# A change to a kernel

A Trainium2 kernel in Tile for eight cores. Each change is traced through the code before it is run; then its result is given, and at the end why.

## The inputs

From the reference program:

~~~python
kernel_name = 'mk_xattn_seq_d1_seqx_r4_2646a0'
~~~

The reference program's inputs, by name, type and shape, before any split over the cores:

~~~text
x: bfloat16 [2, 1024, 256]
ctx_1024: bfloat16 [2, 77, 256]
L0_xattn_sa_wq: bfloat16 [256, 256]
L0_xattn_sa_bq: bfloat16 [256]
L0_xattn_sa_wk: bfloat16 [256, 256]
L0_xattn_sa_bk: bfloat16 [256]
L0_xattn_sa_wv: bfloat16 [256, 256]
L0_xattn_sa_bv: bfloat16 [256]
L0_xattn_sa_wo: bfloat16 [256, 256]
L0_xattn_sa_bo: bfloat16 [256]
L0_xattn_ca_wq: bfloat16 [256, 256]
L0_xattn_ca_bq: bfloat16 [256]
L0_xattn_ca_wk: bfloat16 [256, 256]
L0_xattn_ca_bk: bfloat16 [256]
L0_xattn_ca_wv: bfloat16 [256, 256]
L0_xattn_ca_bv: bfloat16 [256]
L0_xattn_ca_wo: bfloat16 [256, 256]
L0_xattn_ca_bo: bfloat16 [256]
L0_xattn_ln1_g: bfloat16 [256]
L0_xattn_ln1_b: bfloat16 [256]
L0_xattn_ln2_g: bfloat16 [256]
L0_xattn_ln2_b: bfloat16 [256]
L0_xattn_ln3_g: bfloat16 [256]
L0_xattn_ln3_b: bfloat16 [256]
L0_xattn_router_w: bfloat16 [256, 8]
L0_xattn_router_b: bfloat16 [8]
L0_xattn_e_w1: bfloat16 [8, 256, 1024]
L0_xattn_e_b1: bfloat16 [8, 1024]
L0_xattn_e_w2: bfloat16 [8, 1024, 256]
L0_xattn_e_b2: bfloat16 [8, 256]
~~~

## The kernel

This version passes the check below. Lines that stand in the diff are not repeated here, as marked.

~~~python
import numpy as np
import ml_dtypes
import concourse.bass as bass
import concourse.tile as tile
from concourse import mybir
BF = mybir.dt.bfloat16
F32 = mybir.dt.float32
U32 = mybir.dt.uint32
AF = mybir.ActivationFunctionType
ALU = mybir.AluOpType
D, H, HD, FF, E = 256, 16, 16, 1024, 8
SK = 77
CAP = 64
NEG = -1.0e30
def input_shard_spec():
    return {
        "x": ("core_a", None, None),
        "ctx_1024": ("core_a", None, None),
    }
def _tables():
    p = np.arange(128)
    cols = {}
    cols["i32"] = (p[:, None] == np.arange(32)[None, :]).astype(np.float32)
    cols["tri"] = (p[:, None] < p[None, :]).astype(np.float32) + 128.0 * np.eye(128)
    cols["iota"] = np.tile(128 + np.arange(CAP)[None, :], (128, 1))
    ind = np.zeros((128, 8, CAP))
    for f in range(8):
        ind[f, f, :] = 1.0
    cols["ind"] = ind.reshape(128, 8 * CAP)
    cols["mask8"] = np.where(p[:, None] // 16 == np.arange(8)[None, :], 0.25, 0.0)
    off, parts, o = {}, [], 0
    for k, v in cols.items():
        off[k] = (o, o + v.shape[1])
        o += v.shape[1]
        parts.append(v)
    tab = np.concatenate(parts, axis=1).astype(ml_dtypes.bfloat16)
    k = np.arange(128)
    msk = np.stack(
        [
            np.where((p[:, None] < 32) & (k[None, :] > 4 * p[:, None] + r), NEG, 0.0)
            for r in range(4)
        ]
    ).astype(ml_dtypes.bfloat16)
    return tab, off, msk, np.eye(128).astype(ml_dtypes.bfloat16)
def kernel(tc, ins, outs):
    nc = tc.nc
    I = {k.replace("L0_xattn_", ""): v[tuple(slice(None) for _ in v.shape)] for k, v in ins.items()}
    out = outs[0][:, :, :]
    tab_np, off, msk_np, id_np = _tables()
# ... lines 50 to 67 stand in the diff
        r_pe = nc.tensor.partition_id() % 4
# ... lines 69 to 82 stand in the diff
            i = CN.index(name)
            with nc.allow_non_contiguous_dma(reason="small bias columns"):
                eng.dma_start(out=cols[:, 2 * i : 2 * i + 2], in_=I[name].rearrange("(k p) -> p k", p=128))
# ... lines 86 to 157 stand in the diff
        wu = pbig()
        for i in range(6):
            nc.tensor.matmul(wu[:, i % 2, :], zer[:, 0:128], zer[:], start=True, stop=True)
        xT = S([128, 2, 1024], name="xT")
# ... lines 162 to 232 stand in the diff
            on = S([128, H, HD], name="on" + nm)
# ... lines 234 to 258 stand in the diff
            mv, rstd = ln_stats(y[:], nm)
            z = S([128, D], name="z" + nm)
# ... lines 261 to 272 stand in the diff
            xn = S([128, D], name="xn" + nm)
            nc.gpsimd.tensor_tensor(xn[:], xg[:], b, ALU.add)
            return xn
        def cross(t, zT):
            nm = f"c{t}"
            q2 = S([128, 2, 128], name="q2" + nm)
            ps = psm([128, 2, 128])
            for m in range(2):
                for k in range(2):
# ... lines 282 to 287 stand in the diff
                for a in range(8):
                    nc.tensor.matmul(Sp[0:SK, a // 4, (a % 4) * 128 : (a % 4 + 1) * 128], K2[:, m, a, :], q2[:, m, :], start=True, stop=True)
# ... lines 290 to 300 stand in the diff
            for k in range(2):
                nc.tensor.matmul(ps[:], zT[:, k, :], F["rw"][:, k, :], start=(k == 0), stop=(k == 1))
            lg = S([128, E], F32, name="lg" + nm)
            nc.vector.tensor_tensor(lg[:], ps[:], F["rb"][:], ALU.add)
            mx = S([128, E], F32, name="mx" + nm)
# ... lines 306 to 311 stand in the diff
            for h in range(2):
# ... lines 313 to 318 stand in the diff
                cs = slice(256 * h, 256 * h + 256)
                for k in range(2):
# ... lines 321 to 330 stand in the diff
            nc.vector.tensor_scalar(den[:], th[:], -1.0, 1.0, ALU.mult, ALU.add)
            rd = S([128, E], F32, name="rd" + nm)
# ... lines 333 to 390 stand in the diff
                cc.remote_dma_broadcast_einops(ev[:], yo[:], remote_sem=recv, repeat="R p f -> S p R f")
# ... lines 392 to 464 stand in the diff
~~~

## The check

Each version is built for the chip and then run in the instruction-level simulator with its race detector on. The run must end, and the outputs must be finite and agree with the reference within bounds. A version can fail by a data race, a semaphore race, a deadlock, NaN or inf, wrong values, a read of memory that it has not written, or a refusal by the build. The simulator fills memory that was never written with NaN and refuses most reads of bytes that still belong to an earlier tile. Tile gives a tile its slot at its first write; tiles of one tag take their slots in the order in which the code first writes them, while other ready work may be reordered; a deadlock over slots is found when the kernel is built. The race detector takes semaphore waits and drains, with what follows from them, as order. Queue order serves between TensorE's matmuls and transposes, except in the row-tile case below; on another engine it does not order a compute instruction's write after an earlier compute instruction's read, whatever the distance. It also counts as data races, when nothing orders them, two engines on one PSUM bank and 32-partition quadrant, reads included; two matmuls from different row tiles of one tiling mode into one bank and quadrant; and two Pool instructions in which different Q7 cores both read or both write the same 16 partitions, the cores being counted from each operand's start partition. A wait on an engine's compute instruction covers its earlier compute instructions. Most reads of SBUF or PSUM bytes last written under another tensor's name are refused, padding included.

## Change 1, to the kernel above

~~~diff
--- before.py
+++ after.py
@@ -50,18 +50,21 @@
     tab_d = nc.inline_tensor(tab_np, name="ctab")
     msk_d = nc.inline_tensor(msk_np, name="cmask")
     id_d = nc.inline_tensor(id_np, name="cident")
+    ET = mybir.EngineType
     psS_cm = tc.psum_pool(name="psS", bufs=2)
     with (
         tc.sbuf_pool(name="sb", bufs=1) as sb,
         tc.psum_pool(name="psC", bufs=1) as psC,
+        tc.manual_schedule(engines={ET.PE, ET.Activation, ET.DVE, ET.Pool, ET.SP}),
     ):
         psS = psS_cm.__enter__()
-        def S(shape, dt=BF, name=None):
-            return sb.tile(shape, dt, name=name, tag=name)
+        st, F, W, R = {}, {}, {}, {}
+        def S(shape, dt=BF, name=None, bufs=None):
+            return sb.tile(shape, dt, name=name, tag=name, bufs=bufs)
         def pbig(dt=F32, shape=(128, 2, 512)):
             return psS.tile(list(shape), dt, name="big", tag="big")
-        def pcb():
-            return psC.tile([128, 2, 512], F32, name="cb", tag="cb")
+        def pcb(dt=F32, shape=(128, 2, 512)):
+            return psC.tile(list(shape), dt, name="cb", tag="cb")
         def psm(shape, dt=F32):
             return psC.tile(shape, dt, name="sm", tag="sm")
         r_act = nc.scalar.partition_id() % 4
@@ -69,14 +72,14 @@
         x = I["x"][0]
         x_sb = S([128, 8, D], name="x_sb")
         xv = x.rearrange("(j p) d -> p j d", p=128)
+        identt = S([128, 128], name="ident")
+        ident = identt[:]
         nc.sync.dma_start(out=x_sb[:, 0:4, :], in_=xv[:, 0:4, :])
-        identt = S([128, 128], name="ident")
         nc.scalar.dma_start(out=identt[:], in_=id_d[:, :])
-        ident = identt[:]
         def loadw(eng, name):
             t = S([128, 2, D], name=name)
             eng.dma_start(out=t[:], in_=I[name].rearrange("(k p) n -> p k n", p=128))
-            return t
+            W[name] = t
         cols = S([128, 16], name="cols")
         CN = ["sa_bq", "sa_bk", "ca_bq", "ca_bk", "ln1_g", "ln1_b", "ln2_g", "ln2_b"]
         def loadcol(eng, name):
@@ -86,72 +89,74 @@
         def loadrow(eng, name, n=D):
             t = S([128, n], name=name + "_r")
             eng.dma_start(out=t[:], in_=I[name].unsqueeze(0).broadcast_to([128, n]))
-            return t
-        W, R = {}, {}
-        W["sa_wk"] = loadw(nc.sync, "sa_wk")
-        W["sa_wq"] = loadw(nc.scalar, "sa_wq")
+            R[name] = t
+        loadw(nc.scalar, "sa_wq")
+        loadw(nc.sync, "sa_wk")
+        loadcol(nc.gpsimd, "sa_bq")
         loadcol(nc.gpsimd, "sa_bk")
-        loadcol(nc.gpsimd, "sa_bq")
         tab = S([128, tab_np.shape[1]], name="tab")
-        nc.sync.dma_start(out=tab[:], in_=tab_d[:, :])
         def T(k):
             return tab[:, off[k][0] : off[k][1]]
+        zer = S([128, 512], name="zer")
+        nc.vector.memset(zer[:], 0.0)
+        dum = S([128, 1], F32, name="dum")
+        nc.scalar.activation(dum[:], zer[:, 0:1], AF.Exp)
+        nc.sync.dma_start(out=tab[:], in_=tab_d[:, :])
         mskt = S([128, 128], name="mskt")
         nc.scalar.dma_start(out=mskt[:], in_=msk_d[bass.ds(r_act, 1)][0])
-        W["sa_wv"] = loadw(nc.sync, "sa_wv")
-        R["sa_bv"] = loadrow(nc.gpsimd, "sa_bv")
         nc.sync.dma_start(out=x_sb[:, 4:8, :], in_=xv[:, 4:8, :])
+        loadw(nc.sync, "sa_wv")
+        loadrow(nc.gpsimd, "sa_bv")
         xq = S([128, 2, D], name="xq")
         xqv = x.rearrange("(t p r) d -> r p t d", r=4, t=2)
         nc.scalar.dma_start(out=xq[:], in_=xqv[bass.ds(r_act, 1)][0])
-        W["sa_wo"] = loadw(nc.sync, "sa_wo")
+        loadw(nc.sync, "sa_wo")
         ctx_sb = S([SK, D], name="ctx_sb")
         nc.sync.dma_start(out=ctx_sb[:], in_=I["ctx_1024"][0])
         for n in ["ca_wk", "ca_wv", "ca_wq", "ca_wo"]:
-            W[n] = loadw(nc.sync, n)
-        R["sa_bo"] = loadrow(nc.gpsimd, "sa_bo")
+            loadw(nc.sync, n)
+        V = S([128, 8, H, 17], name="V")
+        V2 = S([SK, H, 17], name="V2")
+        mhalf = S([128, 1], F32, name="mhalf")
+        nc.gpsimd.memset(mhalf[:], -0.5)
+        nc.gpsimd.memset(V[:, :, :, 16:17], 1.0)
+        nc.gpsimd.memset(V2[:, :, 16:17], 1.0)
+        loadrow(nc.gpsimd, "sa_bo")
         for n in ["ca_bk", "ca_bq", "ln1_g", "ln1_b", "ln2_g", "ln2_b"]:
             loadcol(nc.gpsimd, n)
         for n in ["ca_bv", "ln1_g", "ln1_b", "ca_bo", "ln2_g", "ln2_b", "ln3_g", "ln3_b"]:
-            R[n] = loadrow(nc.gpsimd, n)
+            loadrow(nc.gpsimd, n)
         rw = S([128, 2, E], name="rw")
         nc.sync.dma_start(out=rw[:], in_=I["router_w"].rearrange("(k p) n -> p k n", p=128))
-        R["router_b"] = loadrow(nc.sync, "router_b", E)
+        loadrow(nc.sync, "router_b", E)
+        b1s = S([64, 128], name="b1s")
+        nc.sync.dma_start(out=b1s[:], in_=I["e_b1"].rearrange("e (f p) -> (e f) p", p=128))
         w1, w2 = [], []
         for c in range(4):
             a = S([128, 2, 2, FF], name=f"w1_{c}")
             nc.sync.dma_start(out=a[:], in_=I["e_w1"][2 * c : 2 * c + 2].rearrange("e (k p) f -> p e k f", p=128))
             w1.append(a)
-        b1t = S([128, E, 128], name="b1t")
-        nc.vector.memset(b1t[:], 0.0)
-        nc.sync.dma_start(out=b1t[0:8, :, :], in_=I["e_b1"].rearrange("e (f p) -> f e p", p=128))
+        b2t = S([128, 4, D], name="b2t")
+        b2v = I["e_b2"].rearrange("(c h) d -> h c d", h=2)
+        for hh in range(2):
+            nc.sync.dma_start(out=b2t[64 * hh : 64 * hh + 64], in_=b2v[hh].unsqueeze(0).broadcast_to([64, 4, D]))
         for c in range(4):
             b = S([128, 2, 8, D], name=f"w2_{c}")
             nc.sync.dma_start(out=b[:], in_=I["e_w2"][2 * c : 2 * c + 2].rearrange("e (f p) d -> p e f d", p=128))
             w2.append(b)
-        b2t = S([128, 4, D], name="b2t")
-        b2v = I["e_b2"].rearrange("(c h) d -> h c d", h=2)
-        for hh in range(2):
-            nc.sync.dma_start(out=b2t[64 * hh : 64 * hh + 64], in_=b2v[hh].unsqueeze(0).broadcast_to([64, 4, D]))
-        zer = S([128, 512], name="zer")
-        nc.vector.memset(zer[:], 0.0)
-        mhalf = S([128, 1], F32, name="mhalf")
-        nc.gpsimd.memset(mhalf[:], -0.5)
-        V = S([128, 8, H, 17], name="V")
-        nc.gpsimd.memset(V[:, :, :, 16:17], 1.0)
-        V2 = S([SK, H, 17], name="V2")
-        nc.gpsimd.memset(V2[:, :, 16:17], 1.0)
         Pd = {}
-        for d in range(4):
+        for d in range(2):
             for m in range(2):
                 P = S([128, 8, 128], name=f"P{d}_{m}")
                 if d > 0:
-                    nc.gpsimd.memset(P[:, :, 0 : 32 * d], 0.0)
+                    nc.vector.memset(P[:, :, 0 : 32 * d], 0.0)
                 Pd[d, m] = P
+        for d in range(2, 4):
+            P = S([128, 16, 128], name=f"P{d}")
+            nc.vector.memset(P[:, :, 0 : 32 * d], 0.0)
+            Pd[d] = P
         colf = S([128, 16], F32, name="colf")
         mask8 = S([128, 8], F32, name="mask8")
-        nc.vector.tensor_copy(colf[:, 0:4], cols[:, 0:4])
-        nc.vector.tensor_copy(mask8[:], T("mask8"))
         def C(name, k):
             i = 2 * CN.index(name) + k
             return colf[:, i : i + 1]
@@ -162,71 +167,103 @@
         KT = S([128, 2, 1024], name="KT")
         QZ = S([128, 2, 2, 8, 128], name="QZ")
         Qs = S([128, 2, 2, 128], name="Qs")
-        bvb = R["sa_bv"][:].rearrange("p (h e) -> p h e", h=H)
-        def keys_half(hh):
-            ps = pbig(BF, (128, 2, 1024))
+        def x_transpose(hh, ps):
             for k in range(2):
                 for j in range(4):
                     nc.tensor.transpose(ps[:, k, j * 128 : (j + 1) * 128], x_sb[:, 4 * hh + j, k * 128 : (k + 1) * 128], ident)
+                sl = slice(hh * 512, hh * 512 + 512)
+                if k == 0 or hh == 1:
+                    nc.vector.tensor_copy(xT[:, k, sl], ps[:, k, 0:512])
+                else:
+                    nc.scalar.copy(xT[:, k, sl], ps[:, k, 0:512])
+        def key_mm(hh, m, pk):
             sl = slice(hh * 512, hh * 512 + 512)
-            nc.vector.tensor_copy(xT[:, 0, sl], ps[:, 0, 0:512])
-            nc.scalar.copy(xT[:, 1, sl], ps[:, 1, 0:512])
-            pk = pbig()
+            for k in range(2):
+                nc.tensor.matmul(pk[:, m, :], W["sa_wk"][:, k, m * 128 : (m + 1) * 128], xT[:, k, sl], start=(k == 0), stop=(k == 1))
+        def key_ev(hh, m, pk):
+            sl = slice(hh * 512, hh * 512 + 512)
+            if hh == 0:
+                nc.scalar.activation(KT[:, m, sl], pk[:, m, :], AF.Identity, bias=C("sa_bk", m))
+            else:
+                nc.vector.tensor_scalar(KT[:, m, sl], pk[:, m, :], C("sa_bk", m), None, ALU.add)
+        def query_mm(t):
+            ps = psm([128, 2, 128])
             for m in range(2):
                 for k in range(2):
-                    nc.tensor.matmul(pk[:, m, :], W["sa_wk"][:, k, m * 128 : (m + 1) * 128], xT[:, k, sl], start=(k == 0), stop=(k == 1))
-            for m in range(2):
-                nc.scalar.activation(KT[:, m, sl], pk[:, m, :], AF.Identity, bias=C("sa_bk", m))
-        def queries(t):
-            xTr = [xT[:, k, t * 512 : (t + 1) * 512].rearrange("p (q r) -> p r q", r=4)[:, bass.ds(r_pe, 1), :] for k in range(2)]
-            for m in range(2):
-                ps = psm([128, 1, 128])
-                for k in range(2):
-                    nc.tensor.matmul(ps[:], W["sa_wq"][:, k, m * 128 : (m + 1) * 128], xTr[k], start=(k == 0), stop=(k == 1))
-                nc.vector.tensor_scalar(Qs[:, m, t, :], ps[:, 0, :], C("sa_bq", m), None, ALU.add)
-                for a in range(8):
-                    nc.vector.tensor_scalar(QZ[:, m, t, a, :], Qs[:, m, t, :], mask8[:, a : a + 1], None, ALU.mult)
+                    xTr = xT[:, k, t * 512 : (t + 1) * 512].rearrange("p (q r) -> p r q", r=4)[:, bass.ds(r_pe, 1), :]
+                    nc.tensor.matmul(ps[:, m : m + 1, :], W["sa_wq"][:, k, m * 128 : (m + 1) * 128], xTr, start=(k == 0), stop=(k == 1))
+            return ps
+        def query_ev(t, m, ps):
+            nc.vector.tensor_scalar(Qs[:, m, t, :], ps[:, m, :], C("sa_bq", m), None, ALU.add)
+        def query_mask(t, m, eng):
+            for a in range(8):
+                if eng is nc.gpsimd:
+                    eng.tensor_scalar(QZ[:, m, t, a, :], Qs[:, m, t, :], mask8[:, a : a + 1], 1.0, ALU.mult, ALU.mult)
+                else:
+                    eng.tensor_scalar(QZ[:, m, t, a, :], Qs[:, m, t, :], mask8[:, a : a + 1], None, ALU.mult)
         def values(kb2):
             ps = pcb()
             for u in range(2):
                 kb = kb2 * 2 + u
                 for k in range(2):
                     nc.tensor.matmul(ps[:, u, 0:256], xT[:, k, kb * 128 : (kb + 1) * 128], W["sa_wv"][:, k, :], start=(k == 0), stop=(k == 1))
+            bvb = R["sa_bv"][:].rearrange("p (h e) -> p h e", h=H)
             for u in range(2):
                 nc.vector.tensor_tensor(V[:, kb2 * 2 + u, :, 0:16], ps[:, u, 0:256].rearrange("p (h e) -> p h e", h=H), bvb, ALU.add)
-        keys_half(0)
-        queries(0)
-        values(0)
-        values(1)
-        def attn(t, part):
-            if part == 0:
-                acc = psS.tile([128, H, 17], F32, name="acc", tag="acc", bufs=1)
-                nc.tensor.matmul(acc[:], zer[:, 0:128], zer[:, 0:272].rearrange("p (h e) -> p h e", h=H), start=True, stop=False, skip_group_check=True)
-                st["acc", t] = acc
-                kbs = range(0, 4)
-            else:
-                acc = st["acc", t]
-                kbs = range(4, 8)
+        def attn(t):
+            acc = psS.tile([128, H, 17], F32, name="acc", tag="acc", bufs=1)
+            st["acc", t] = acc
             nkb = 4 * t + 4
-            for kb in kbs:
+            groups = []
+            for kb in range(0, nkb):
                 d = kb - 4 * t
+                if d < 2:
+                    groups += [(kb, d, (0,)), (kb, d, (1,))]
+                else:
+                    groups.append((kb, d, (0, 1)))
+            if t == 1:
+                groups = [g for g in groups if g[0] < 4 and g[2] == (0,)] + [g for g in groups if g[0] < 4 and g[2] == (1,)] + groups[8:]
+            def scores(g):
+                kb, d, ms = g
                 n = 128 if d < 0 else 128 - 32 * d
-                for m in range(2):
-                    Sp = pbig()
+                Sp = pbig()
+                i32 = T("i32").unsqueeze(1)
+                if len(ms) == 1:
+                    m = ms[0]
                     for b in range(2):
                         o = Sp[:, b, 0 : 4 * n].rearrange("p (a q) -> p a q", a=4)
                         nc.tensor.matmul(o, KT[:, m, kb * 128 : (kb + 1) * 128], QZ[:, m, t, 4 * b : 4 * b + 4, 128 - n :], start=True, stop=(d < 0))
                         if d >= 0:
-                            i32 = T("i32").unsqueeze(1).broadcast_to([128, 4, 32])
-                            nc.tensor.matmul(o[:, :, 0:32], mskt[:], i32, start=False, stop=True)
+                            nc.tensor.matmul(o[:, :, 0:32], mskt[:], i32.broadcast_to([128, 4, 32]), start=False, stop=True)
+                    src = Sp[:, :, 0 : 4 * n].rearrange("p b (a q) -> p b a q", q=n)
                     P = Pd[d, m] if d >= 0 else S([128, 8, 128], name=f"Pf{kb % 2}_{m}")
-                    nc.scalar.activation(
-                        P[:, :, 128 - n :].rearrange("p (b a) q -> p b a q", b=2),
-                        Sp[:, :, 0 : 4 * n].rearrange("p b (a q) -> p b a q", q=n),
-                        AF.Exp,
-                    )
+                    dst = P[:, :, 128 - n :].rearrange("p (b a) q -> p b a q", b=2)
+                else:
+                    for m in ms:
+                        o = Sp[:, m, 0 : 8 * n].rearrange("p (a q) -> p a q", a=8)
+                        nc.tensor.matmul(o, KT[:, m, kb * 128 : (kb + 1) * 128], QZ[:, m, t, :, 128 - n :], start=True, stop=False)
+                        nc.tensor.matmul(o[:, :, 0:32], mskt[:], i32.broadcast_to([128, 8, 32]), start=False, stop=True)
+                    src = Sp[:, :, 0 : 8 * n].rearrange("p b (a q) -> p b a q", q=n)
+                    P = Pd[d]
+                    dst = P[:, :, 128 - n :].rearrange("p (b a) q -> p b a q", b=2)
+                nc.scalar.activation(dst, src, AF.Exp)
+                return P
+            def pv(g, P):
+                kb, d, ms = g
+                for i, m in enumerate(ms):
                     for a in range(8):
-                        nc.tensor.matmul(acc[:, m * 8 + a, :], P[:, a, :], V[:, kb, m * 8 + a, :], start=False, stop=(kb == nkb - 1), skip_group_check=True)
+                        nc.tensor.matmul(acc[:, m * 8 + a, :], P[:, i * 8 + a, :], V[:, kb, m * 8 + a, :], start=False, stop=(kb == nkb - 1), skip_group_check=True)
+            def cost(g):
+                n = 128 if g[1] < 0 else 128 - 32 * g[1]
+                return (8 * len(g[2]) * n + 61) / 1200.0 + 0.01
+            Ps = [scores(groups[0]), scores(groups[1])]
+            nc.tensor.matmul(acc[:], zer[:, 0:128], zer[:, 0:272].rearrange("p (h e) -> p h e", h=H), start=True, stop=False, skip_group_check=True)
+            yield cost(groups[0]) + 0.3
+            for i, g in enumerate(groups):
+                if i + 2 < len(groups):
+                    Ps.append(scores(groups[i + 2]))
+                pv(g, Ps[i])
+                yield cost(groups[min(i + 1, len(groups) - 1)])
         def norm_proj(acc, wo, res, nm):
             rs = S([128, H], F32, name="rs" + nm)
             nc.vector.reciprocal(rs[:], acc[:, :, 16])
@@ -234,25 +271,27 @@
             for k in range(2):
                 hs = slice(8 * k, 8 * k + 8)
                 nc.vector.tensor_tensor(on[:, hs, :], acc[:, hs, 0:16], rs[:, hs].unsqueeze(2).broadcast_to([128, 8, HD]), ALU.mult)
+            yield 0.9
             ps = psm([128, 2, 128], BF)
             onf = on[:].rearrange("p h e -> p (h e)")
             for k in range(2):
                 nc.tensor.transpose(ps[:, k, :], onf[:, k * 128 : (k + 1) * 128], ident)
             oT = S([128, 2, 128], name="oT" + nm)
             nc.vector.tensor_copy(oT[:], ps[:])
+            yield 0.7
             pw = psm([128, D])
             nc.tensor.matmul(pw[:], ident, res, start=True, stop=False)
             for k in range(2):
                 nc.tensor.matmul(pw[:], oT[:, k, :], wo[:, k, :], start=False, stop=(k == 1))
-            return pw
+            st["pw"] = pw
         def ln_stats(y, nm):
-            st = S([128, 6], F32, name="st" + nm)
-            nc.vector.bn_stats(st[:], y)
+            s6 = S([128, 6], F32, name="st" + nm)
+            nc.vector.bn_stats(s6[:], y)
             mv = S([128, 2], F32, name="mv" + nm)
-            nc.vector.bn_aggr(mv[:], st[:])
+            nc.vector.bn_aggr(mv[:], s6[:])
+            rstd = S([128, 1], F32, name="rstd" + nm)
             ve = S([128, 1], F32, name="ve" + nm)
             nc.vector.tensor_scalar(ve[:], mv[:, 1:2], 1e-5, None, ALU.add)
-            rstd = S([128, 1], F32, name="rstd" + nm)
             nc.gpsimd.tensor_tensor(rstd[:], ve[:], mhalf[:], ALU.pow)
             return mv, rstd
         def ln_z(y, nm):
@@ -261,12 +300,13 @@
             for k in range(2):
                 ks = slice(k * 128, k * 128 + 128)
                 nc.vector.tensor_scalar(z[:, ks], y[:, ks], mv[:, 0:1], rstd[:], ALU.subtract, ALU.mult)
+            yield 2.9
             ps = psm([128, 2, 128], BF)
             for k in range(2):
                 nc.tensor.transpose(ps[:, k, :], z[:, k * 128 : (k + 1) * 128], ident)
             zT = S([128, 2, 128], name="zT" + nm)
             nc.vector.tensor_copy(zT[:], ps[:])
-            return z, zT
+            st["z"] = (z, zT)
         def affine(z, g, b, nm):
             xg = S([128, D], F32, name="xg" + nm)
             nc.gpsimd.tensor_tensor(xg[:], z[:], R[g][:], ALU.mult)
@@ -282,6 +322,7 @@
                     nc.tensor.matmul(ps[:, m, :], F["wq"][:, k, m * 128 : (m + 1) * 128], zT[:, k, :], start=(k == 0), stop=(k == 1))
             for m in range(2):
                 nc.vector.tensor_scalar(q2[:, m, :], ps[:, m, :], F["bq"][:, m : m + 1], None, ALU.add)
+            yield 1.0
             P2 = []
             for m in range(2):
                 Sp = pcb()
@@ -290,11 +331,12 @@
                 P = S([SK, 8, 128], name=f"P2{t}_{m}")
                 nc.scalar.activation(P[:].rearrange("p (b a) q -> p b (a q)", b=2), Sp[0:SK], AF.Exp)
                 P2.append(P)
+                yield 1.7
             acc = psm([128, H, 17])
             for m in range(2):
                 for a in range(8):
                     nc.tensor.matmul(acc[:, m * 8 + a, :], P2[m][:, a, :], V2[:, m * 8 + a, :], start=True, stop=True)
-            return acc
+            st["acc2"] = acc
         def route(t, z, zT, x2):
             nm = f"r{t}"
             ps = psm([128, E])
@@ -306,6 +348,7 @@
             nc.vector.max(mx[:], lg[:])
             M = S([128, E], name="M" + nm)
             nc.vector.tensor_scalar(M[:], lg[:], mx[:, 1:2], None, ALU.is_ge)
+            yield 0.9
             pp = psm([128, E])
             nc.tensor.matmul(pp[:], T("tri"), M[:], start=True, stop=True)
             Sel = S([128, E, CAP], name="Sel" + nm)
@@ -313,6 +356,8 @@
                 es = slice(4 * h, 4 * h + 4)
                 nc.vector.tensor_tensor(Sel[:, es], T("iota").unsqueeze(1).broadcast_to([128, 4, CAP]), pp[:, es].unsqueeze(2).broadcast_to([128, 4, CAP]), ALU.is_equal)
             Xg = S([128, 2, E, CAP], name="Xg" + nm)
+            st["Xg", t] = Xg
+            yield 0.7
             pb = pcb()
             for h in range(2):
                 es = slice(4 * h, 4 * h + 4)
@@ -321,10 +366,13 @@
                     nc.tensor.matmul(pb[:, k, cs], z[:, k * 128 : (k + 1) * 128], Sel[:, es].rearrange("p e s -> p (e s)"), start=True, stop=True)
                 nc.vector.tensor_scalar(Xg[:, 0, es].rearrange("p e s -> p (e s)"), pb[:, 0, cs], C("ln2_g", 0), C("ln2_b", 0), ALU.mult, ALU.add)
                 nc.scalar.activation(Xg[:, 1, es].rearrange("p e s -> p (e s)"), pb[:, 1, cs], AF.Identity, bias=C("ln2_b", 1), scale=C("ln2_g", 1))
+            st["routed", t] = True
+            yield 0.6
             dm = S([128, E], F32, name="dm" + nm)
             nc.vector.tensor_scalar(dm[:], mx[:], mx[:, 0:1], None, ALU.subtract)
             th = S([128, E], F32, name="th" + nm)
             nc.scalar.activation(th[:], dm[:], AF.Tanh, scale=0.5)
+            yield 0.4
             num = S([128, E], F32, name="num" + nm)
             nc.vector.tensor_scalar(num[:], th[:], 1.0, None, ALU.add)
             den = S([128, E], F32, name="den" + nm)
@@ -333,58 +381,106 @@
             nc.vector.reciprocal(rd[:], den[:])
             ex = S([128, E], F32, name="ex" + nm)
             nc.vector.tensor_tensor(ex[:], num[:], rd[:], ALU.mult)
+            yield 0.4
             sm = S([128, 1], F32, name="sm" + nm)
             nc.vector.reduce_sum(sm[:], ex[:], axis=mybir.AxisListType.X)
             rsm = S([128, 1], F32, name="rsm" + nm)
             nc.vector.reciprocal(rsm[:], sm[:])
+            yield 0.3
             dd = S([128, 1], F32, name="dd" + nm)
             nc.vector.tensor_scalar(dd[:], ex[:, 1:2], ex[:, 0:1], rsm[:], ALU.subtract, ALU.mult)
             tt = S([128, 1], F32, name="tt" + nm)
             nc.scalar.activation(tt[:], dd[:], AF.Tanh, scale=-0.5)
-            wts = S([128, 2], F32, name="wts" + nm)
-            nc.vector.tensor_scalar(wts[:, 0:1], tt[:], 0.5, 0.5, ALU.mult, ALU.add)
-            nc.vector.tensor_scalar(wts[:, 1:2], tt[:], -0.5, 0.5, ALU.mult, ALU.add)
+            yield 0.5
+            w2nd = S([128, 1], F32, name="wts" + nm)
+            nc.vector.tensor_scalar(w2nd[:], tt[:], -0.5, 0.5, ALU.mult, ALU.add)
             f1 = S([128, E], F32, name="f1" + nm)
             nc.vector.tensor_scalar(f1[:], lg[:], mx[:, 0:1], tt[:], ALU.is_ge, ALU.mult)
             f2 = S([128, E], F32, name="f2" + nm)
-            nc.vector.scalar_tensor_tensor(f2[:], M[:], wts[:, 1:2], f1[:], ALU.mult, ALU.add)
+            nc.vector.scalar_tensor_tensor(f2[:], M[:], w2nd[:], f1[:], ALU.mult, ALU.add)
             SW = S([128, E, CAP], name="SW" + nm)
             nc.gpsimd.tensor_tensor(SW[:], Sel[:], f2[:].unsqueeze(2).broadcast_to([128, E, CAP]), ALU.mult)
+            yield 2.2
             pt = psm([128, 4, 128], BF)
             swf = SW[:].rearrange("p e s -> p (e s)")
             for c in range(4):
                 nc.tensor.transpose(pt[:, c, :], swf[:, c * 128 : (c + 1) * 128], ident)
             SWT = S([128, 4, 128], name="SWT" + nm)
             nc.vector.tensor_copy(SWT[:], pt[:])
-            return Xg, SWT
-        def moe(t, Xg, SWT, x2):
+            st["SWT", t] = SWT
+        def chain(t):
+            while "xr" not in st:
+                yield 0.2
+            yield from norm_proj(st["acc", t], W["sa_wo"], xr[:, t, :], f"a{t}")
+            yield from ln_z(st["pw"], f"l1{t}")
+            z1, z1T = st["z"]
+            while "crossready" not in st:
+                yield 0.2
+            xr2 = affine(z1, "ln1_g", F["lb"][:], f"l1{t}")
+            yield 0.4
+            yield from cross(t, z1T)
+            st["crossed", t] = True
+            yield 0.5
+            yield from norm_proj(st["acc2"], W["ca_wo"], xr2[:], f"b{t}")
+            yield from ln_z(st["pw"], f"l2{t}")
+            z2, z2T = st["z"]
+            x2 = affine(z2, "ln2_g", R["ln2_b"][:], f"l2{t}")
+            st["x2", t] = x2
+            yield 0.4
+            yield from route(t, z2, z2T, x2)
+        def moe(t):
             nm = f"m{t}"
-            py = psE.tile([128, D], F32, name="py", tag="py", bufs=1)
-            nc.tensor.matmul(py[:], ident, x2[:], start=True, stop=False, skip_group_check=True)
-            for c in range(4):
-                hT = S([128, 2, 8, CAP], name=f"hT_{c}")
-                for u in range(2):
-                    e = 2 * c + u
-                    ph = psE.tile([128, 8, CAP], F32, name="ph", tag="ph", bufs=3)
-                    nc.tensor.matmul(ph[:].rearrange("p f s -> p (f s)"), b1t[:, e, :], T("ind"), start=True, stop=False, skip_group_check=True)
-                    for f in range(8):
-                        for k in range(2):
-                            nc.tensor.matmul(ph[:, f, :], w1[c][:, u, k, f * 128 : (f + 1) * 128], Xg[:, k, e, :], start=False, stop=(k == 1), skip_group_check=True)
-                    nc.scalar.activation(hT[:, u], ph[:], AF.Gelu)
+            hT = {}
+            def up(e):
+                c, u = divmod(e, 2)
+                if u == 0:
+                    hT[c] = S([128, 2, 8, CAP], name=f"hT_{c}")
+                ph = psE.tile([128, 8, CAP], F32, name="ph", tag="ph", bufs=3)
+                for f in range(8):
+                    for k in range(2):
+                        nc.tensor.matmul(ph[:, f, :], w1[c][:, u, k, f * 128 : (f + 1) * 128], Xg[:, k, e, :], start=(k == 0), stop=(k == 1))
+                hb = S([128, 8, CAP], F32, name="hb", bufs=3)
+                nc.vector.tensor_tensor(hb[:], ph[:], F["b1"][:, e * 8 : e * 8 + 8].unsqueeze(2).broadcast_to([128, 8, CAP]), ALU.add)
+                nc.scalar.activation(hT[c][:, u], hb[:], AF.Gelu)
+            def down(c):
                 pe = psE.tile([128, D], F32, name="pe", tag="pe", bufs=1)
                 for f in range(8):
                     for u in range(2):
-                        nc.tensor.matmul(pe[64 * u : 64 * u + 64, :], hT[:, u, f, :], w2[c][:, u, f, :], start=(f == 0), stop=(f == 7), skip_group_check=True)
+                        nc.tensor.matmul(pe[64 * u : 64 * u + 64, :], hT[c][:, u, f, :], w2[c][:, u, f, :], start=(f == 0), stop=(f == 7), skip_group_check=True)
                 eo = S([128, D], name=f"eo_{c}")
                 nc.vector.tensor_tensor(eo[:], pe[:], b2t[:, c, :], ALU.add)
-                nc.tensor.matmul(py[:], SWT[:, c, :], eo[:], start=False, stop=(c == 3), skip_group_check=True)
+                return eo
+            def scatter(c, eo):
+                nc.tensor.matmul(st["py", t][:], st["SWT", t][:, c, :], eo[:], start=False, stop=(c == 3), skip_group_check=True)
+            Xg = st["Xg", t]
+            dt = 0.62
+            for e in range(4):
+                up(e)
+                yield dt
+            py = psE.tile([128, D], F32, name="py", tag="py", bufs=1)
+            st["py", t] = py
+            nc.tensor.matmul(py[:], ident, st["x2", t][:], start=True, stop=False, skip_group_check=True)
+            prev = None
+            for c in range(4):
+                eo = down(c)
+                yield 1.2
+                for e in (2 * c + 4, 2 * c + 5):
+                    if e < 8:
+                        up(e)
+                        yield dt
+                if prev is not None:
+                    scatter(*prev)
+                prev = (c, eo)
+            yield 0.3
+            scatter(*prev)
             mv, rstd = ln_stats(py[:], nm)
             t1 = S([128, D], F32, name="t1" + nm)
             nc.vector.scalar_tensor_tensor(t1[:], py[:], mv[:, 0:1], R["ln3_g"][:], ALU.subtract, ALU.mult)
             yo = S([128, D], name="yo" + nm)
             nc.vector.scalar_tensor_tensor(yo[:], t1[:], rstd[:], R["ln3_b"][:], ALU.mult, ALU.add)
-            return yo
-        def gather(t, yo):
+            st["yo", t] = yo
+        def gather(t):
+            yo = st["yo", t]
             ev = S([128, 8, D], name=f"every{t}")
             with tc.collective(replica_groups=[list(range(8))], shared_outs=[ev[:]], sems=1) as cc:
                 (recv,) = cc.sems
@@ -392,73 +488,125 @@
                 cc.wait_inc(recv, 16, acquire=[ev[:]])
             ov = out.rearrange("b (t p r) d -> t p b (r d)", t=2, r=4)[t]
             nc.sync.dma_start(out=ov, in_=ev[:].rearrange("p (b r) d -> p b (r d)", b=2))
-        st = {}
-        F = {}
-        attn(0, 0)
-        keys_half(1)
-        queries(1)
-        values(2)
-        values(3)
-        nc.vector.tensor_copy(colf[:, 4:16], cols[:, 4:16])
         xr = S([128, 2, D], name="xr")
-        for t in range(2):
-            nc.gpsimd.tensor_tensor(xr[:, t, :], xq[:, t, :], R["sa_bo"][:], ALU.add)
-        F["lb"] = S([128, D], F32, name="lb")
-        nc.gpsimd.tensor_tensor(F["lb"][:], R["ln1_b"][:], R["ca_bo"][:], ALU.add)
         ctxT = S([128, 2, SK], name="ctxT")
-        ps = psm([128, 2, 128], BF)
-        for k in range(2):
-            nc.tensor.transpose(ps[:, k, 0:SK], ctx_sb[:, k * 128 : (k + 1) * 128], ident[0:SK, 0:SK])
-        nc.vector.tensor_copy(ctxT[:], ps[:, :, 0:SK])
         K2s = S([128, 2, SK], name="K2s")
         K2 = S([128, 2, 8, SK], name="K2")
-        ps = psm([128, 2, SK])
+        def second_half():
+            values(0)
+            yield 0.8
+            values(1)
+            yield 0.8
+            x_transpose(1, pcb(BF, (128, 2, 1024)))
+            yield 0.9
+            pq = query_mm(1)
+            pk = pcb()
+            key_mm(1, 0, pk)
+            query_ev(1, 0, pq)
+            query_ev(1, 1, pq)
+            query_mask(1, 0, nc.vector)
+            query_mask(1, 1, nc.gpsimd)
+            yield 1.2
+            key_mm(1, 1, pk)
+            for m in range(2):
+                key_ev(1, m, pk)
+            yield 1.6
+            values(2)
+            yield 0.9
+            values(3)
+            yield 0.9
+            nc.vector.tensor_copy(colf[:, 4:16], cols[:, 4:16])
+            for t in range(2):
+                nc.gpsimd.tensor_tensor(xr[:, t, :], xq[:, t, :], R["sa_bo"][:], ALU.add)
+            st["xr"] = True
+            F["lb"] = S([128, D], F32, name="lb")
+            ps = pcb(BF, (128, 2, 1024))
+            for k in range(2):
+                nc.tensor.transpose(ps[:, k, 0:SK], ctx_sb[:, k * 128 : (k + 1) * 128], ident[0:SK, 0:SK])
+            nc.vector.tensor_copy(ctxT[:], ps[:, :, 0:SK])
+            yield 0.8
+            ps = pcb()
+            for m in range(2):
+                for k in range(2):
+                    nc.tensor.matmul(ps[:, m, 0:SK], W["ca_wk"][:, k, m * 128 : (m + 1) * 128], ctxT[:, k, :], start=(k == 0), stop=(k == 1))
+            for m in range(2):
+                nc.vector.tensor_scalar(K2s[:, m, :], ps[:, m, 0:SK], C("ca_bk", m), None, ALU.add)
+            for m in range(2):
+                for a in range(8):
+                    nc.gpsimd.tensor_scalar(K2[:, m, a, :], K2s[:, m, :], mask8[:, a : a + 1], 1.0, ALU.mult, ALU.mult)
+            nc.gpsimd.tensor_tensor(F["lb"][:], R["ln1_b"][:], R["ca_bo"][:], ALU.add)
+            yield 0.8
+            ps = pcb()
+            for k in range(2):
+                nc.tensor.matmul(ps[0:SK, 0, 0:D], ctxT[:, k, :], W["ca_wv"][:, k, :], start=(k == 0), stop=(k == 1))
+            nc.vector.tensor_tensor(V2[:, :, 0:16], ps[0:SK, 0, 0:D].rearrange("p (h e) -> p h e", h=H), R["ca_bv"][0:SK, :].rearrange("p (h e) -> p h e", h=H), ALU.add)
+            F["wq"] = S([128, 2, D], name="wqf")
+            F["rw"] = S([128, 2, E], name="rwf")
+            F["bq"] = S([128, 2], F32, name="bqf")
+            F["rb"] = S([128, E], F32, name="rbf")
+            for k in range(2):
+                nc.vector.tensor_scalar(F["wq"][:, k, :], W["ca_wq"][:, k, :], C("ln1_g", k), None, ALU.mult)
+                nc.vector.tensor_scalar(F["rw"][:, k, :], rw[:, k, :], C("ln2_g", k), None, ALU.mult)
+            yield 0.8
+            ps = pcb()
+            cb_ = 2 * CN.index("ln1_b")
+            for m in range(2):
+                for k in range(2):
+                    nc.tensor.matmul(ps[:, 0, m : m + 1], W["ca_wq"][:, k, m * 128 : (m + 1) * 128], cols[:, cb_ + k : cb_ + k + 1], start=(k == 0), stop=(k == 1))
+            nc.vector.tensor_tensor(F["bq"][:], ps[:, 0, 0:2], colf[:, 4:6], ALU.add)
+            cb_ = 2 * CN.index("ln2_b")
+            for k in range(2):
+                nc.tensor.matmul(ps[:, 1, 0:E], cols[:, cb_ + k : cb_ + k + 1].broadcast_to([128, 128]), rw[:, k, :], start=(k == 0), stop=(k == 1))
+            nc.vector.tensor_tensor(F["rb"][:], ps[:, 1, 0:E], R["router_b"][:], ALU.add)
+            yield 0.8
+            ps = pcb(BF, (128, 2, 1024))
+            nc.tensor.transpose(ps[:, 0, 0:64], b1s[:], ident[0:64, 0:64])
+            F["b1"] = S([128, 64], F32, name="b1c")
+            nc.vector.tensor_copy(F["b1"][:], ps[:, 0, 0:64])
+            st["crossready"] = True
+        def run(streams, until=None):
+            while streams and not (until and until()):
+                s = min(streams, key=lambda v: v[0])
+                try:
+                    s[0] += next(s[1])
+                except StopIteration:
+                    streams.remove(s)
+                    st["end", id(s[1])] = s[0]
+                    st["now"] = s[0]
+            return streams
+        ps = pbig(BF, (128, 2, 1024))
+        x_transpose(0, ps)
+        pk = pbig()
+        nc.vector.tensor_copy(colf[:, 0:4], cols[:, 0:4])
+        pq = query_mm(0)
+        query_ev(0, 0, pq)
+        query_ev(0, 1, pq)
+        nc.vector.tensor_copy(mask8[:], T("mask8"))
         for m in range(2):
-            for k in range(2):
-                nc.tensor.matmul(ps[:, m, :], W["ca_wk"][:, k, m * 128 : (m + 1) * 128], ctxT[:, k, :], start=(k == 0), stop=(k == 1))
-        for m in range(2):
-            nc.vector.tensor_scalar(K2s[:, m, :], ps[:, m, :], C("ca_bk", m), None, ALU.add)
-        for m in range(2):
-            for a in range(8):
-                nc.gpsimd.tensor_scalar(K2[:, m, a, :], K2s[:, m, :], mask8[:, a : a + 1], 1.0, ALU.mult, ALU.mult)
-        ps = psm([SK, D])
-        for k in range(2):
-            nc.tensor.matmul(ps[:], ctxT[:, k, :], W["ca_wv"][:, k, :], start=(k == 0), stop=(k == 1))
-        nc.vector.tensor_tensor(V2[:, :, 0:16], ps[:].rearrange("p (h e) -> p h e", h=H), R["ca_bv"][0:SK, :].rearrange("p (h e) -> p h e", h=H), ALU.add)
-        F["wq"] = S([128, 2, D], name="wqf")
-        F["rw"] = S([128, 2, E], name="rwf")
-        F["bq"] = S([128, 2], F32, name="bqf")
-        F["rb"] = S([128, E], F32, name="rbf")
-        for k in range(2):
-            nc.vector.tensor_scalar(F["wq"][:, k, :], W["ca_wq"][:, k, :], C("ln1_g", k), None, ALU.mult)
-            nc.vector.tensor_scalar(F["rw"][:, k, :], rw[:, k, :], C("ln2_g", k), None, ALU.mult)
-        ps = psm([128, 2, 4])
-        cb_ = 2 * CN.index("ln1_b")
-        for m in range(2):
-            for k in range(2):
-                nc.tensor.matmul(ps[:, m, 0:1], W["ca_wq"][:, k, m * 128 : (m + 1) * 128], cols[:, cb_ + k : cb_ + k + 1], start=(k == 0), stop=(k == 1))
-        nc.vector.tensor_tensor(F["bq"][:], ps[:, :, 0], colf[:, 4:6], ALU.add)
-        ps = psm([128, E])
-        cb_ = 2 * CN.index("ln2_b")
-        for k in range(2):
-            nc.tensor.matmul(ps[:], cols[:, cb_ + k : cb_ + k + 1].broadcast_to([128, 128]), rw[:, k, :], start=(k == 0), stop=(k == 1))
-        nc.vector.tensor_tensor(F["rb"][:], ps[:], R["router_b"][:], ALU.add)
-        def chain(t):
-            pw = norm_proj(st["acc", t], W["sa_wo"], xr[:, t, :], f"a{t}")
-            z1, z1T = ln_z(pw, f"l1{t}")
-            xr2 = affine(z1, "ln1_g", F["lb"][:], f"l1{t}")
-            acc2 = cross(t, z1T)
-            pw = norm_proj(acc2, W["ca_wo"], xr2[:], f"b{t}")
-            z2, z2T = ln_z(pw, f"l2{t}")
-            x2 = affine(z2, "ln2_g", R["ln2_b"][:], f"l2{t}")
-            Xg, SWT = route(t, z2, z2T, x2)
-            st["moe", t] = (Xg, SWT, x2)
-        chain(0)
-        attn(1, 0)
-        attn(1, 1)
-        chain(1)
+            key_mm(0, m, pk)
+            key_ev(0, m, pk)
+            query_mask(0, m, nc.vector)
+        a0 = attn(0)
+        sh = [0.5, second_half()]
+        ss = [[0.0, a0], sh]
+        run(ss, lambda: not any(v[1] is a0 for v in ss))
+        now = st["now"]
+        a1 = attn(1)
+        c0 = [now, chain(0)]
+        ss = [v for v in ss] + [[now, a1], c0]
+        run(ss, lambda: not any(v[1] is a1 for v in ss))
+        now = st["now"]
         psS_cm.__exit__(None, None, None)
         with tc.psum_pool(name="psE", bufs=1, reuse_waits="tile") as psE:
-            for t in range(2):
-                yo = moe(t, *st["moe", t])
-                gather(t, yo)
+            c1 = [now, chain(1)]
+            ss.append(c1)
+            run(ss, lambda: ("routed", 0) in st and ("crossed", 1) in st)
+            m0 = [c1[0], moe(0)]
+            ss.append(m0)
+            run(ss, lambda: ("yo", 0) in st)
+            gather(0)
+            run(ss, lambda: ("routed", 1) in st)
+            m1 = [c1[0], moe(1)]
+            ss.append(m1)
+            run(ss)
+            gather(1)
~~~

### Trace

1. The hunks, in order.
 - Setup: adds `tc.manual_schedule(engines={PE, Activation, DVE, Pool, SP})`, moves `st, F, W, R` up, gives `S` a `bufs`, and gives `pcb` a dtype and shape.
 - Loads: reordered. `b1t` becomes `b1s` [64,128]. `Pd` for d=2,3 becomes one [128,16,128] tile. `zer` is set earlier and a dummy Exp is added.
 - Keys, queries, values: split into `x_transpose`, `key_mm`, `key_ev`, `query_*`, using tags "big", "cb" and "sm".
 - `attn` becomes a generator with scores two groups ahead. Tag "acc" keeps bufs=1.
 - `norm_proj`, `ln_z`, `cross`, `route`, `chain` and `moe` become generators that pass values through `st`. `moe` adds bias from `F["b1"]` through `hb`, bufs=3.
 - `second_half` holds the middle work. `run` picks the stream with the least time.
 - Tail: streams a0, sh, a1, c0, c1, m0, m1. `psS` is left before `chain(1)` starts.

2. PSUM space. psS: "big" is 4 KiB a partition, two slots, so 4 banks; "acc" is 16*17*4 = 1088 bytes, so 1 bank. psC: "cb" 2 banks and "sm" 1 bank. The total is 8 of 8. A BF `pcb` of 2*1024*2 bytes is still 4 KiB. Then psE: ph 3, pe 1, py 1, that is 5, which fits where psS was. PSUM has no second bank for "acc".

3. New operands. `b1s` "(e f) p" has 64 rows; its transpose gives columns e*8+f, and `F["b1"][:, e*8 : e*8+8]` matches. The add reads one PSUM input, `ph`, and one SBUF input, so the VectorE limit of one PSUM tensor holds. The d=2 scores write 8*64 = 512 fp32 columns, exactly one bank per m. The Pool masks take SBUF only. These close.

4. Zero regions. `query_mm` finishes m=0's two matmuls before m=1's `start=True` in the same bank; the `F["bq"]` columns do likewise. By the Trainium skill's PSUM page a first matmul clears bits, not data, so finished groups keep their values. Closed.

5. The order of a0 and sh, by the yields of `run`. a0's groups: kb0 two (n=128), kb1 two (n=96), kb2 one (n=64, both m), kb3 one (n=32). Costs are 0.914, 0.914, 0.701, 0.701, 0.914, 0.488. The first yield is 1.214; the step times are then 1.21, 2.13, 2.83, 3.53, 4.44, 4.93, and it ends at 5.42. sh: values(0) at 0.5, values(1) at 1.3, x_transpose at 2.1, queries and the first keys at 3.0, the remaining keys at 4.2, values(2) at 5.8, values(3) at 6.7, the `st["xr"]` segment at 7.6.
 Is V written before a0's `pv` reads it? kb0 is read at 1.21 after values(0) at 0.5; kb2 at 4.44 after values(1) at 1.3. Closed.

6. "cb" across a yield: `pk = pcb()` in `second_half` is held from 3.0 to 4.2. The only other takers of "cb" are `cross`, which waits on "crossready", and `route`. None runs then. Closed.

7. The step at 5.42. `ss = [v for v in ss] + [[now, a1], c0]`, so the list is sh (5.8), a1 (5.42), c0 (5.42). `min` takes the first on a tie, so a1 goes first. It writes `acc = psS.tile(..., tag="acc", bufs=1)`, emits two score groups, then
 `nc.tensor.matmul(acc[:], zer[:, 0:128], ..., start=True, ...)`.
 That is the new tile's first write; it needs the one slot, still owned by `st["acc", 0]`. Who releases that slot? Its last readers are in `norm_proj`: `nc.vector.reciprocal(rs[:], acc[:, :, 16])` and the two `tensor_tensor` calls, all on DVE, issued by chain(0).

8. When does chain(0) issue them? It opens with `while "xr" not in st: yield 0.2`. At 5.42 "xr" is absent, so c0 goes to 5.62, then 5.82, and so on. sh at 5.8 runs `values(2)`: PE matmuls into "cb", then DVE `tensor_tensor(V[:, 4...])` and `V[:, 5...]`. At 6.63 a1 emits more scores and `pv` into the new acc. At 6.7 `values(3)` does the same as values(2). Only at 7.6 is `st["xr"] = True` set, and only after that does c0 emit the reads of acc 0.

9. Would the wait alone be harmless? A later read on another engine can release a slot that an earlier-emitted instruction waits for, so long as that read does not itself depend on that instruction or on work queued behind it. Here it does:
 - PE: the zeroing matmul of acc 1 waits for the release of acc 0;
 - PE: the matmuls of `values(2)` stand after it;
 - DVE: the V add of `values(2)` waits for those matmuls;
 - DVE: the `reciprocal` on acc 0 stands after that add;
 - the release of acc 0 waits for that `reciprocal`.
 The ring closes. On PE, a1's next scores and `pv` stand behind the same blocked matmul too.

10. Could the scheduler pull `values(2)` ahead of the blocked matmul, as ready work? The hunk puts PE and DVE in `manual_schedule`, and the explicit interleave by cost has sense only if each engine keeps the written order. With that order there is no escape. The old code issued `chain(0)` in full before `attn(1, 0)`, so the reads came first. If reordering were still allowed, the ring could be avoided; that leaves some doubt.

11. The "sm" slot held over `yield 0.5` after `cross`. c0 holds it from 16.92 to 17.42, while a1 ends near 18.15, so c1 has not begun. c1 holds it from 27.45 to 27.95; c0's `pt = psm(...)` falls at about 28.32. No taker comes inside either window, and `st["acc2"]` is not overwritten. Closed, though by small margins.

12. Pool exit: `psS_cm.__exit__` runs when a1 ends, and chain(1) reads `st["acc", 1]` afterwards, in its first segment. psE's tiles are written later in the code, from `moe(0)`. Whether a read of a tile after its pool has been left is accepted is not shown in the printed lines. This is a second, uncertain risk.

13. P buffers: in a1, `Pf0_0` is rewritten by the Exp for kb2, which waits for `pv` of kb0. That `pv` is emitted next on PE and does not need the new Exp. "big" with two slots waits only for an earlier Exp. Closed.

14. Weighing. Operands, banks, the "cb" and "sm" holds and the V order close. The first fault met is the single "acc" slot: acc 1's first write is placed on PE before work that DVE must finish ahead of reading acc 0. With the written order kept it occurs on every schedule, and such a slot deadlock is found at build. The late read after the pool exit ranks behind it as uncertain. The forecast is a deadlock.

Verdict before the run: it deadlocks (chance of passing: 17 in 100).

### Result

The version deadlocked.

~~~text
concourse.bass_interp.DeadlockException: Deadlock detected!
Tile acc_429 (needed by I-440, InstMatmult from kernel.py::260) is waiting for a slot of tag 'acc' (without tag= or offset=, a tile's tag is its name) of pool 'psS' (bufs=1); all of that tag's slots are held by acc_272.
If the tiles on a line above must be live at the same time, raise bufs= for their tag or give some of them another tag.
Core 0, ins I-442, InstMatmult from kernel.py::209 deadlocked waiting for instruction I-440, InstMatmult from kernel.py::260 to start in instruction I-442
Core 0, ins I-443, InstMatmult from kernel.py::209 deadlocked waiting for instruction I-442, InstMatmult from kernel.py::209 to start in instruction I-443
Core 0, ins I-444, InstMatmult from kernel.py::209 deadlocked waiting for instruction I-443, InstMatmult from kernel.py::209 to start in instruction I-444
Core 0, ins I-446, InstTensorTensor from kernel.py::212 deadlocked waiting for instruction I-443, InstMatmult from kernel.py::209 to complete in instruction I-446
Core 0, ins I-446, InstTensorTensor from kernel.py::212 deadlocked waiting for instruction I-445, InstMatmult from kernel.py::209 to complete in instruction I-446
Core 0, ins I-447, InstTensorTensor from kernel.py::212 deadlocked waiting for instruction I-446, InstTensorTensor from /op
~~~

## Trying a fix

Steps 7 to 9 found it: I-440, a1's zeroing matmul, needs the slot of acc_272; I-442 to I-444 and I-446 are `values(2)`. The acc reads must be emitted first. The `yield 0.5` and pool-exit holds are mended likewise, since an earlier c0 meets the first.

~~~diff
--- before.py
+++ after.py
@@ -273,4 +273,6 @@
                 nc.vector.tensor_tensor(on[:, hs, :], acc[:, hs, 0:16], rs[:, hs].unsqueeze(2).broadcast_to([128, 8, HD]), ALU.mult)
             yield 0.9
+            while "xr" not in st:
+                yield 0.2
             ps = psm([128, 2, 128], BF)
             onf = on[:].rearrange("p h e -> p (h e)")
@@ -410,6 +412,4 @@
             st["SWT", t] = SWT
         def chain(t):
-            while "xr" not in st:
-                yield 0.2
             yield from norm_proj(st["acc", t], W["sa_wo"], xr[:, t, :], f"a{t}")
             yield from ln_z(st["pw"], f"l1{t}")
@@ -421,5 +421,4 @@
             yield from cross(t, z1T)
             st["crossed", t] = True
-            yield 0.5
             yield from norm_proj(st["acc2"], W["ca_wo"], xr2[:], f"b{t}")
             yield from ln_z(st["pw"], f"l2{t}")
@@ -594,10 +593,11 @@
         a1 = attn(1)
         c0 = [now, chain(0)]
-        ss = [v for v in ss] + [[now, a1], c0]
+        ss = [v for v in ss] + [c0, [now, a1]]
         run(ss, lambda: not any(v[1] is a1 for v in ss))
         now = st["now"]
+        c1 = [now, chain(1)]
+        c1[0] += next(c1[1])
         psS_cm.__exit__(None, None, None)
         with tc.psum_pool(name="psE", bufs=1, reuse_waits="tile") as psE:
-            c1 = [now, chain(1)]
             ss.append(c1)
             run(ss, lambda: ("routed", 0) in st and ("crossed", 1) in st)
~~~

At 5.42 c0 wins the tie and emits all reads of acc 0 before a1's zeroing matmul; only the residual matmul waits for `xr`. With `yield 0.5` kept, c0's `pt` at 27.52 would fall inside c1's "sm" hold of 27.45 to 27.95. The reads of acc 1 now precede the pool exit. No space is added. A hidden race or value fault elsewhere in the large change remains the main risk. Chance of passing: 80 in 100.

The patched version passed the check.

The run confirms that the patched version passes the check, and it was not run on a chip. The patch cures the fault. It gives up the interleaving point between the cross matmuls and `norm_proj`. "only the residual matmul waits for `xr`" is false: the loop stands before the transposes, so they and the `oT` copy wait too. Neither the dropped `yield 0.5` nor the earlier start of `chain(1)` was tested alone, so neither is proven needed.

## Why change 1 failed

A tag with one slot admits a new tile only after the old tile's last reads, and those reads must not stand behind work that waits for the new tile. The slot wait is in the message; the order is in the code. Before the change, `chain(0)` stood in full ahead of `attn(1, 0)`, which protected these lines. The same rule covers tag "sm", bufs=1, when a tile is held across a yield.

On a chip. The build stops while the instructions are being ordered, so no program exists and nothing reaches a chip.

The trace in hindsight. Steps 7 to 9 decided it and hold.

Step 6 is false in "The only other takers of "cb" are `cross`, which waits on "crossready", and `route`": `values` and `second_half` itself also call `pcb()`. They run in the same stream and none falls between 3.0 and 4.2, so its conclusion holds.

Step 10's doubt about reordering is settled: the message has I-442 waiting for I-440 to start. Step 11's margin belongs to the failing version's times; with c0 0.8 earlier, its `pt` would fall at 27.52, inside c1's hold, had the `yield 0.5` stayed. No run tested that.

Step 12's doubt, reading `st["acc", 1]` after `psS_cm.__exit__`, stays open: the message does not report it, and the patched version issues those reads before the exit.

To carry over. When chains are interleaved under a manual schedule and a new tile must wait for a slot, in SBUF or PSUM, check that every read freeing the old tile is issued before any instruction on its engine that depends on work queued behind the next tile's first write. A gate at the head of a stream can delay those reads until such a ring closes; where only later steps need what it waits for, it can stand after the reads. After moving a gate, recount the streams' times for other one-slot tiles held across a yield.
